# A change to a kernel

A Trainium2 kernel in Tile for eight cores. Each change is traced through the code before it is run; then its result is given, and at the end why.

## The inputs

From the reference program:

~~~python
kernel_name = 'mk_sandwich_d1_jaxref_r8_547120'
~~~

The reference program's inputs, by name, type and shape, before any split over the cores:

~~~text
L0_attn_hidden_states: bfloat16 [1, 1024, 512]
L0_attn_in_proj_w: bfloat16 [18560, 512]
L0_attn_conv_w: bfloat16 [10240, 1, 4]
L0_attn_conv_b: bfloat16 [10240]
L0_attn_dt_bias: bfloat16 [128]
L0_attn_A_log: bfloat16 [128]
L0_attn_D: bfloat16 [128]
L0_attn_norm_w: bfloat16 [8192]
L0_attn_out_proj_w: bfloat16 [512, 8192]
L0_ffn_w_gate: bfloat16 [1376, 512]
L0_ffn_w_up: bfloat16 [1376, 512]
L0_ffn_w_down: bfloat16 [512, 1376]
~~~

## The kernel

This version passes the check below.

~~~python
import numpy as np
import ml_dtypes
import concourse.tile as tile
import concourse.bass as bass
from concourse import mybir
BF = mybir.dt.bfloat16
F32 = mybir.dt.float32
AF = mybir.ActivationFunctionType
OP = mybir.AluOpType
ALL = [list(range(8))]
PSUM = bass.MemoryType.PSUM
EIGHT = ("core_a", "core_b", "hbm")
NC = 8
H = 16
EPS = 1e-5
MAGIC = 12582912.0
NI = 11
NDIAG = (2, 1)
EARLY = [0, 1, 2, 3, 4]
CT_ = 0.5 - 2.0 ** -17
def input_shard_spec():
    return {
        "L0_attn_dt_bias": (EIGHT,),
        "L0_attn_A_log": (EIGHT,),
        "L0_attn_D": (EIGHT,),
        "L0_attn_norm_w": (EIGHT,),
        "L0_attn_out_proj_w": (None, EIGHT),
        "L0_ffn_w_gate": (EIGHT, None),
        "L0_ffn_w_up": (EIGHT, None),
        "L0_ffn_w_down": (EIGHT, None),
    }
def _consts():
    ident = np.eye(128, dtype=np.float32)
    sel = np.zeros((128, 240), np.float32)
    for p in range(128):
        sel[p, 112 + p % 16] = 1.0
    mov = np.zeros((128, 4, 128), np.float32)
    vb = np.zeros((128, 4, 32), np.float32)
    for j in range(4):
        for s in range(3):
            vb[:, j, 12 + s] = 1.0
            for h in range(4):
                mov[32 * j + 4 * s + h, h, :] = 1.0
    pen_s = np.zeros((4, 32, 128), np.float32)
    pen_m = np.zeros((4, 32, 4, 128), np.float32)
    for b in range(32):
        for i in range(4):
            pen_s[:, b, 4 * b + i] = 2.0 ** (36 * i)
            if i < 3:
                pen_m[:, b, :, 4 * b + i] = -(2.0 ** (14 - 36 * (i + 1)))
        pen_m[:, b, :, 0:4 * b] = -(2.0 ** 17)
    cat = np.concatenate([ident, sel, pen_m.reshape(128, 512), vb.reshape(128, 128), pen_s.reshape(128, 128),
                          mov.reshape(128, 512)], axis=1)
    tri = np.triu(np.ones((128, 128), np.float32))
    return cat.astype(ml_dtypes.bfloat16), np.concatenate([tri, np.ones((128, 128), np.float32)], axis=1)
def kernel(tc, ins, outs):
    nc = tc.nc
    v, sc, gp, pe, sy = nc.vector, nc.scalar, nc.gpsimd, nc.tensor, nc.sync
    x_d = ins["L0_attn_hidden_states"]
    w_d = ins["L0_attn_in_proj_w"]
    cw_d = ins["L0_attn_conv_w"]
    cb_d = ins["L0_attn_conv_b"]
    out_d = outs[0]
    cbf, cf32 = _consts()
    cbf_d = nc.inline_tensor(cbf, name="cst_bf")
    cf_d = nc.inline_tensor(cf32, name="cst_f32")
    from contextlib import ExitStack
    with ExitStack() as es:
        P1 = es.enter_context(tc.tile_pool(name="one", bufs=1))
        PW = es.enter_context(tc.tile_pool(name="work", bufs=2))
        PX = es.enter_context(tc.tile_pool(name="px", bufs=5))
        PLm = es.enter_context(tc.tile_pool(name="plm", bufs=8))
        PM = es.enter_context(tc.tile_pool(name="pm", bufs=8, space=PSUM))
        ph1 = ExitStack()
        PB = ph1.enter_context(tc.tile_pool(name="ph1", bufs=1))
        PC = ph1.enter_context(tc.tile_pool(name="cacc", bufs=8))
        def mt():
            return PM.tile([128, 512], F32, name="m", tag="m")
        def tt():
            return mt()[:].bitcast(BF)
        pid = sy.partition_id()
        ET = mybir.EngineType
        ms = ExitStack()
        ms.enter_context(tc.manual_schedule())
        xo = PW.tile([128, 512], BF, name="xo", tag="z")
        sy.dma_start(out=xo[:], in_=x_d[0, bass.ds(pid * 128, 128), :])
        cst = P1.tile([128, 1136], BF, name="cst")
        sc.dma_start(out=cst[:], in_=cbf_d[:, 0:1136])
        ident = cst[:, 0:128]
        sel = cst[:, 128:368]
        pen_m = cst[:, 368:880]
        vbc = cst[:, 880:1008]
        pen_s = cst[:, 1008:1136]
        sm = P1.tile([128, 3, 16], BF, name="sm")
        for i, n in enumerate(("dt_bias", "A_log", "D")):
            sc.dma_start(out=sm[:, i, :], in_=ins["L0_attn_" + n][:].unsqueeze(0).to_broadcast([128, 16]))
        apid = sc.partition_id()
        cwb = PB.tile([128, 10, 4], BF, name="cwb")
        cbb = PB.tile([128, 10], BF, name="cbb")
        for (j0, n, r0) in ((8, 1, apid * 128 + 8192), (9, 1, apid * 128 + 9216), (0, 8, apid * 1024)):
            sc.dma_start(out=cwb[:, j0:j0 + n, :], in_=cw_d[bass.ds(r0, 128 * n), :, :].rearrange("(t p) o k -> p t (o k)", p=128))
            sc.dma_start(out=cbb[:, j0:j0 + n], in_=cb_d[bass.ds(r0, 128 * n)].rearrange("(t p) -> p t", p=128))
        cf = P1.tile([128, 256], F32, name="cf")
        sc.dma_start(out=cf[:], in_=cf_d[:, :])
        tri, ones = cf[:, 0:128], cf[:, 128:256]
        natw = P1.tile([128, 18, 512], BF, name="natw", tag="WgT")
        slot = [0]
        def load_w(row0, n):
            t = natw[:, slot[0]:slot[0] + 2, :]
            slot[0] += 2
            sy.dma_start(out=t[:, 0:n, :], in_=w_d[bass.ds(row0, 128 * n), :].rearrange("(t p) d -> p t d", p=128))
            return t
        nat = {}
        nat["bc"] = natw[:, 16:18, :]
        sy.dma_start(out=nat["bc"][:, 0, :], in_=w_d[bass.ds(pid * 128 + 16384, 128), :])
        sy.dma_start(out=nat["bc"][:, 1, :], in_=w_d[bass.ds(pid * 128 + 17408, 128), :])
        ndt = PW.tile([16, 512], BF, name="ndt", tag="xw")
        sy.dma_start(out=ndt[:], in_=w_d[bass.ds(pid * 16 + 18432, 16), :])
        nat["x0"] = load_w(pid * 1024 + 8192, 2)
        for i in range(1, 4):
            nat["x%d" % i] = load_w(pid * 1024 + 8192 + 256 * i, 2)
        for i in range(4):
            nat["g%d" % i] = load_w(pid * 1024 + 256 * i, 2)
        nwb = PB.tile([128, 8], BF, name="nwb")
        sc.dma_start(out=nwb[:], in_=ins["L0_attn_norm_w"][:].rearrange("(t p) -> p t", p=128))
        def stats(src, n, nm):
            st = PW.tile([128, v.BN_STATS_DIM], F32, name="st" + nm, tag="st")
            mv = PW.tile([128, v.BN_AGGR_DIM], F32, name="mv" + nm, tag="mv")
            v.bn_stats(st[0:n, :], src)
            v.bn_aggr(mv[0:n, :], st[0:n, :])
            return mv
        mhalf = P1.tile([128, 1], F32, name="mhalf")
        v.memset(mhalf[:], -0.5)
        oneb = P1.tile([128, 1], BF, name="oneb")
        v.memset(oneb[:], 1.0)
        def rstd(out, var):
            v.tensor_scalar(out, var, EPS, None, OP.add)
            return gp.tensor_tensor(out, out, mhalf[0:out.shape[0], :], OP.pow)
        mv = stats(xo[:], 128, "a")
        rs = PW.tile([128, 1], F32, name="rs", tag="rs")
        first_pow = rstd(rs[:], mv[:, 1:2])
        ho = PW.tile([128, 512], BF, name="ho", tag="z")
        first_ho = v.tensor_scalar(ho[:], xo[:], mv[:, 0:1], rs[:], OP.subtract, OP.mult)
        pt = tt()
        for k in range(4):
            pe.transpose(pt[:, 128 * k:128 * k + 128], ho[:, 128 * k:128 * k + 128], ident)
        hTm = PW.tile([128, 512], BF, name="hTm", tag="xw")
        first_hTm = v.tensor_copy(hTm[:], pt[:, 0:512])
        hT = PB.tile([128, 8, 512], BF, name="hT")
        with tc.collective(replica_groups=ALL, shared_outs=[hT[:]], sems=1) as cc:
            inc = cc.remote_dma_broadcast_einops(hT[:], hTm[:], remote_sem=cc.sems[0], repeat="R p f -> S p R f")
            cc.wait_inc(cc.sems[0], inc, acquire=[hT[:]])
        hTv = hT[:].rearrange("p r (k t) -> p r k t", k=4)
        cw = P1.tile([128, 10, 4], F32, name="cw")
        cb = P1.tile([128, 10], F32, name="cb")
        nw = P1.tile([128, 8], F32, name="nw")
        smf = P1.tile([128, 3, 16], F32, name="smf")
        DI = P1.tile([128, 16, 128], BF, name="DI")
        vbig = PB.tile([128, 8, 128], BF, name="vbig", tag="dg")
        Dl = P1.tile([128, 16], BF, name="Dl")
        sc.copy(smf[:], sm[:])
        gp.tensor_copy(vbig[:], vbc.unsqueeze(1).to_broadcast([128, 8, 128]))
        WT = PB.tile([128, 18, 4, 128], BF, name="WT")
        def wtrans(src, j, n, eng):
            p = tt()
            for t in range(n):
                for k in range(4):
                    pe.transpose(p[:, (t * 4 + k) * 128:(t * 4 + k + 1) * 128], src[:, t, 128 * k:128 * k + 128], ident)
            dst = WT[:, j:j + n, :, :].rearrange("p a k c -> p (a k c)")
            if eng:
                sc.copy(dst, p[:, 0:n * 512])
            else:
                v.tensor_copy(dst, p[:, 0:n * 512])
        def wx(i, eng):
            wtrans(nat["x%d" % i], 2 * i, 2, eng)
        def wg(i, eng):
            wtrans(nat["g%d" % i], 10 + 2 * i, 2, eng)
        xpre = PB.tile([128, 10, 516], BF, name="xpre")
        halo = PB.tile([128, 10, 3], BF, name="halo")
        v.memset(xpre[:, :, 0:3], 0.0)
        BT = PB.tile([128, 512], BF, name="BT")
        CT = P1.tile([128, 1024], BF, name="CT")
        Btok = P1.tile([128, 8, 128], BF, name="Btok")
        xtok = {}
        Gm = P1.tile([128, 8, 128], BF, name="Gm")
        acc = {}
        def proj(j, hf):
            ps = mt()
            for k in range(4):
                pe.matmul(ps[:], WT[:, j, k, :], hTv[:, 4 * hf:4 * hf + 4, k, :], start=(k == 0), stop=(k == 3))
            return ps
        def UP(j, hf):
            ps = proj(j, hf)
            sc.copy(xpre[:, j, 3:515], ps[:])
        def UC(j, hf, part=(0, 4)):
            k0 = 0 if j >= 8 else NDIAG[hf]
            if part[0] == 0:
                if j >= 8:
                    acc[j, hf] = BT[:] if j == 8 else CT[:, 512 * hf:512 * hf + 512]
                else:
                    acc[j, hf] = PC.tile([128, 512], BF, name="ca", tag="ca")[:]
            a = acc[j, hf]
            for k in range(max(k0, part[0]), part[1]):
                if k == k0:
                    v.tensor_scalar(a, xpre[:, j, k:k + 512], cw[:, j, k:k + 1], cb[:, j:j + 1], OP.mult, OP.add)
                else:
                    v.scalar_tensor_tensor(a, xpre[:, j, k:k + 512], cw[:, j, k:k + 1], a, OP.mult, OP.add)
        WdtT = PB.tile([128, 4, 16], BF, name="WdtT")
        p = tt()
        for k in range(4):
            pe.transpose(p[:, 16 * k:16 * k + 16], ndt[:, 128 * k:128 * k + 128], ident[0:16, 0:16])
        v.tensor_copy(WdtT[:].rearrange("p k c -> p (k c)"), p[:, 0:64])
        wtrans(nat["bc"], 8, 2, 0)
        wx(0, 0)
        Aneg = P1.tile([128, 16], F32, name="Aneg")
        sc.activation(Aneg[:], smf[:, 1, :], AF.Exp)
        v.tensor_scalar(Aneg[:], Aneg[:], -1.0, None, OP.mult)
        wx(1, 1)
        sc.copy(cw[:], cwb[:])
        sc.copy(cb[:], cbb[:])
        pd = mt()
        for c in range(NC):
            for k in range(4):
                pe.matmul(pd[:, 16 * c:16 * c + 16], hTv[:, c, k, :], WdtT[:, k, :], start=(k == 0), stop=(k == 3))
        def small(nm):
            return (P1 if nm in ("dec", "wdt") else PB).tile([128, 128], F32, name=nm)
        def c8(t):
            return t[:].rearrange("p (c h) -> p c h", c=8)
        dtr, dta, dtv, adt = small("dtr"), small("dta"), small("dtv"), small("adt")
        acs, tot, dec, wdt, vv = (small(n) for n in ("acs", "tot", "dec", "wdt", "vv"))
        v.tensor_tensor(c8(dtr), pd[:, 0:128].rearrange("p (c h) -> p c h", c=8),
                        smf[:, 0, :].unsqueeze(1).to_broadcast([128, 8, 16]), OP.add)
        v.tensor_copy(Dl[:], smf[:, 2, :])
        UP(8, 0)
        sc.activation(dta[:], dtr[:], AF.Abs)
        sc.activation(dta[:], dta[:], AF.Exp, scale=-1.0)
        UP(9, 0)
        wx(2, 0)
        UC(8, 0, (0, 2))
        sc.activation(dta[:], dta[:], AF.Ln, bias=1.0)
        v.scalar_tensor_tensor(dtv[:], dtr[:], 0.0, dta[:], OP.max, OP.add)
        v.tensor_tensor(c8(adt), c8(dtv), Aneg[:].unsqueeze(1).to_broadcast([128, 8, 16]), OP.mult)
        v.tensor_scalar(vv[:], dtv[:], 1e-30, None, OP.max)
        UP(0, 0)
        pa = mt()
        pe.matmul(pa[:, 0:128], tri, adt[:], start=True, stop=True)
        pe.matmul(pa[:, 128:256], ones, adt[:], start=True, stop=True)
        sc.activation(vv[:], vv[:], AF.Ln)
        UC(8, 0, (2, 4))
        UP(1, 0)
        wx(3, 1)
        UP(2, 0)
        stat = PB.tile([128, 8, 128], BF, name="stat")
        acs3 = PB.tile([128, 3, 128], BF, name="acs3")
        mov = P1.tile([128, 8, 512], BF, name="mov", tag="gate1")
        for j in range(4):
            sy.dma_start(out=mov[32 * j:32 * j + 12, :, :],
                         in_=cbf_d[32 * j:32 * j + 12, 1136:1648].unsqueeze(1).to_broadcast([12, 8, 512]))
        def split(src, put):
            cur = src
            for s in range(3):
                put(s, cur)
                if s < 2:
                    nb = PW.tile([128, 128], BF, name="nb", tag="nb")
                    nr = PW.tile([128, 128], F32, name="nr", tag="nr")
                    v.tensor_copy(nb[:], cur[:])
                    v.tensor_tensor(nr[:], cur[:], nb[:], OP.subtract)
                    cur = nr
        def put_v(s, cur):
            v.tensor_copy(vbig[:].rearrange("p c (j r) -> p c j r", j=4)[:, :, :, 4 * s:4 * s + 4],
                          cur[:].rearrange("p (c j h) -> p c j h", c=8, j=4))
        def put_a(s, cur):
            v.tensor_copy(acs3[:, s, :].rearrange("p (j c h) -> p c j h", c=8, j=4),
                          cur[:].rearrange("p (c j h) -> p c j h", c=8, j=4))
        v.tensor_copy(acs[:], pa[:, 0:128])
        split(acs, put_a)
        UP(3, 0)
        p = tt()
        for s in range(3):
            pe.transpose(p[:, 128 * s:128 * s + 128], acs3[:, s, :], ident)
        aT = PB.tile([128, 3, 128], BF, name="aT")
        v.tensor_tensor(vv[:], vv[:], acs[:], OP.subtract)
        v.tensor_copy(aT[:].rearrange("p s l -> p (s l)"), p[:, 0:384])
        aD = nc.dram_tensor("aD", [128, 3, 128], BF)
        sy.dma_start(out=aD[:, :, :], in_=aT[:])
        for j in range(4):
            sy.dma_start(out=mov[32 * j + 12:32 * j + 15, :, :].rearrange("s c (h l) -> s (c h) l", h=4),
                         in_=aD[32 * j:32 * j + 32, :, :].rearrange("a s l -> s a l"))
        v.tensor_copy(tot[:], pa[:, 128:256])
        split(vv, put_v)
        v.tensor_tensor(wdt[:], tot[:], acs[:], OP.subtract)
        ub = PB.tile([128, 128], BF, name="ub")
        sc.activation(ub[:], acs[:], AF.Exp)
        sc.activation(dec[:], tot[:], AF.Exp)
        sc.activation(wdt[:], wdt[:], AF.Exp)
        UP(4, 0)
        UC(9, 0)
        p = tt()
        for c in range(NC):
            pe.transpose(p[:, 128 * c:128 * c + 128], vbig[:, c, :], ident)
        v.tensor_copy(stat[:].rearrange("p c s -> p (c s)"), p[:])
        p = tt()
        pe.transpose(p[:, 0:128], ub[:], ident)
        uT = PB.tile([128, 128], BF, name="uT")
        v.tensor_copy(uT[:], p[:, 0:128])
        v.tensor_tensor(wdt[:], wdt[:], dtv[:], OP.mult)
        uD = nc.dram_tensor("uD", [128, 128], BF)
        sy.dma_start(out=uD[:, :], in_=uT[:])
        UP(5, 0)
        UC(0, 0)
        UP(6, 0)
        UC(1, 0)
        Ls = {}
        lastf = [None, None, None]
        def act(out, src, f):
            if lastf[0] != f:
                lastf[0], lastf[2] = f, lastf[1]
            if lastf[2] is None:
                lastf[1] = sc.activation(out, src, f)
            else:
                with tc.issue_after(lastf[2].ins):
                    lastf[1] = sc.activation(out, src, f)
        def decay(c):
            es_ = [mt() for _ in range(4)]
            Ls[c] = PLm.tile([128, 16, 128], BF, name="L", tag="L")
            for j, e in enumerate(es_):
                q = slice(32 * j, 32 * j + 32)
                pe.matmul(e[:], pen_s[q, :], pen_m[q, :], start=True, stop=False, tile_position=(32 * j, 0))
            for j, e in enumerate(es_):
                pe.matmul(e[:], stat[32 * j:32 * j + 15, c, :], mov[32 * j:32 * j + 15, c, :],
                          start=False, stop=True, tile_position=(32 * j, 0))
            for j, e in enumerate(es_):
                act(Ls[c][:, 4 * j:4 * j + 4, :].rearrange("p h l -> p (h l)"), e[:], AF.Exp)
        gp.tensor_tensor(DI[:], ident.unsqueeze(1).to_broadcast([128, 16, 128]),
                         Dl[:].unsqueeze(2).to_broadcast([128, 16, 128]), OP.mult)
        mx = max(NDIAG)
        dg = PB.tile([128, 8, mx, 128], BF, name="dg", tag="dg")
        for j in range(8):
            for k in range(mx):
                gp.tensor_scalar(dg[:, j, k, :], ident, cw[:, j, k:k + 1], None, OP.mult)
        def silu(out, src):
            return act(out, src, AF.Silu)
        def BC(hf):
            o = 512 * hf
            silu(BT[:], BT[:])
            silu(CT[:, o:o + 512], CT[:, o:o + 512])
            p = tt()
            for c in range(4):
                pe.transpose(p[:, 128 * c:128 * c + 128], BT[:, 128 * c:128 * c + 128], ident)
            v.tensor_copy(Btok[:, 4 * hf:4 * hf + 4, :].rearrange("p c s -> p (c s)"), p[:, 0:512])
            pg = mt()
            for c in range(4):
                q = o + 128 * c
                pe.matmul(pg[:, 128 * c:128 * c + 128], BT[:, 128 * c:128 * c + 128], CT[:, q:q + 128], start=True, stop=True)
            v.tensor_copy(Gm[:, 4 * hf:4 * hf + 4, :].rearrange("p c s -> p (c s)"), pg[:])
        def XT(c):
            hf, o = c // 4, 128 * (c % 4)
            nd = NDIAG[hf]
            xtok[c] = PX.tile([128, 1024], BF, name="xt", tag="xt")
            for g in range(2):
                ps = mt()
                for jj in range(4):
                    j = 4 * g + jj
                    q = slice(128 * jj, 128 * jj + 128)
                    pe.matmul(ps[:, q], acc[j, hf][:, 128 * (c % 4):128 * (c % 4) + 128], ident, start=True, stop=(nd == 0))
                    for k in range(nd):
                        pe.matmul(ps[:, q], xpre[:, j, o + k:o + k + 128], dg[:, j, k, :], start=False, stop=(k == nd - 1))
                silu(xtok[c][:, 512 * g:512 * g + 512], ps[:])
        gates = [None, None]
        def GT(j, hf):
            if gates[hf] is None:
                gates[hf] = P1.tile([128, 8, 512], BF, name="gate%d" % hf, tag="gate%d" % hf)
            ps = proj(10 + j, hf)
            silu(gates[hf][:, j, :], ps[:])
        WoT = P1.tile([128, 8, 512], BF, name="WoT")
        won = []
        wonb = P1.tile([128, 8, 512], BF, name="wonb", tag="gate0")
        def WOL():
            for i in range(4):
                won.append(wonb[:, 2 * i:2 * i + 2, :])
                sy.dma_start(out=won[i].rearrange("p a b -> p (a b)"), in_=ins["L0_attn_out_proj_w"][128 * i:128 * i + 128, :])
        def WO(jj):
            p = tt()
            for a in range(2):
                j = 2 * jj + a
                for i in range(4):
                    pe.transpose(p[:, (4 * a + i) * 128:(4 * a + i + 1) * 128],
                                 won[i].rearrange("p a b -> p (a b)")[:, 128 * j:128 * j + 128], ident)
            for a in range(2):
                j = 2 * jj + a
                v.tensor_scalar(WoT[:, j, :], p[:, 512 * a:512 * a + 512], nw[:, j:j + 1], None, OP.mult)
        recv = [P1.tile([128, 514], BF, name="recv%d" % c) for c in range(NC)]
        cus, states, zs, sqs = {}, {}, {}, {}
        def h64(ap):
            return ap.rearrange("p (h e) -> p h e", e=64)
        def CL(c):
            cus[c] = PW.tile([128, 16, 128], BF, name="cu", tag="cu")
            sy.dma_start(out=cus[c][:].rearrange("p h l -> p (h l)"),
                         in_=uD[16 * c:16 * c + 16, :].rearrange("h l -> (h l)").unsqueeze(0).to_broadcast([128, 2048]))
        def MC(c):
            M = Ls[c]
            v.tensor_tensor(M[:], M[:], Gm[:, c, :].unsqueeze(1).to_broadcast([128, 16, 128]), OP.mult)
            if c > 0:
                cu = cus[c]
                v.tensor_tensor(cu[:], cu[:], CT[:, 128 * c:128 * c + 128].unsqueeze(1).to_broadcast([128, 16, 128]), OP.mult)
        def ST(c):
            if c >= NC - 1:
                return
            xw = PW.tile([128, 1024], BF, name="xw", tag="xw")
            gp.tensor_tensor(h64(xw[:]), h64(xtok[c][:]),
                             wdt[:, 16 * c:16 * c + 16].unsqueeze(2).to_broadcast([128, 16, 64]), OP.mult)
            new = PW.tile([128, 1024], BF, name="state", tag="state")
            if c > 0:
                sd = P1.tile([128, 1024], BF, name="sd", tag="sd")
                gp.tensor_tensor(h64(sd[:]), h64(states[c - 1][:]),
                                 dec[:, 16 * c:16 * c + 16].unsqueeze(2).to_broadcast([128, 16, 64]), OP.mult)
            for g in range(2):
                s5 = slice(512 * g, 512 * g + 512)
                pS = mt()
                pe.matmul(pS[:], Btok[:, c, :], xw[:, s5], start=True, stop=True)
                if c > 0:
                    v.tensor_tensor(new[:, s5], pS[:], sd[:, s5], OP.add)
                else:
                    v.tensor_copy(new[:, s5], pS[:])
            states[c] = new
        def Y(c):
            hf, cq = c // 4, c % 4
            M = Ls[c]
            z = PW.tile([128, 8, 128], BF, name="z", tag="z")
            sq = P1.tile([128, 8, 128], BF, name="sq", tag="sq")
            zs[c], sqs[c] = z, sq
            for g in range(2):
                py = mt()
                for jj in range(4):
                    for b in range(2):
                        h = 8 * g + 2 * jj + b
                        o = py[64 * b:64 * b + 64, 128 * jj:128 * jj + 128]
                        xh = xtok[c][:, 64 * h:64 * h + 64]
                        pe.matmul(o, xh, M[:, h, :], start=True, stop=False)
                        pe.matmul(o, xh, DI[:, h, :], start=False, stop=(c == 0))
                        if c > 0:
                            pe.matmul(o, states[c - 1][:, 64 * h:64 * h + 64], cus[c][:, h, :], start=False, stop=True)
                v.tensor_tensor(z[:, 4 * g:4 * g + 4, :], py[:].rearrange("p (j l) -> p j l", j=4),
                                gates[hf][:, 4 * g:4 * g + 4, 128 * cq:128 * cq + 128], OP.mult)
                sc.activation(sq[:, 4 * g:4 * g + 4, :].rearrange("p j l -> p (j l)"), py[:], AF.Square)
        def OPJ(c):
            z, sq = zs[c], sqs[c]
            ob, os = mt(), mt()
            for j in range(8):
                pe.matmul(ob[:], z[:, j, :], WoT[:, j, :], start=(j == 0), stop=(j == 7))
            for j in range(8):
                pe.matmul(os[:, 0:1], sq[:, j, :], oneb[:], start=(j == 0), stop=(j == 7))
            snd = PW.tile([128, 514], BF, name="snd", tag="snd")
            sc.copy(snd[:, 0:512], ob[:])
            v.tensor_copy(snd[:, 512:513], os[:, 0:1])
            v.tensor_tensor(snd[:, 513:514], os[:, 0:1], snd[:, 512:513], OP.subtract)
            with tc.collective(replica_groups=ALL, shared_outs=[recv[c][:]], sems=1) as cc:
                inc = cc.remote_dma_broadcast_einops(recv[c][:], snd[:], remote_sem=cc.sems[0],
                                                     rearrange="R (S t) e -> S (R t) e")
                cc.wait_inc(cc.sems[0], inc, acquire=[recv[c][:]])
        WgT = P1.tile([128, 8, 8, 172], BF, name="WgT", tag="WgT")
        WdT = P1.tile([128, NI, 8, 64], BF, name="WdT")
        WgTf = WgT[:].rearrange("p a r c -> p a (r c)")
        n1, n2 = [], []
        def FWL():
            for nm in ("L0_ffn_w_gate", "L0_ffn_w_up"):
                t = PW.tile([128, 2, 512], BF, name="n1", tag="cu")
                sy.dma_start(out=t[:, 0, :], in_=ins[nm][0:128, :])
                sy.dma_start(out=t[0:44, 1, :], in_=ins[nm][128:172, :])
                n1.append(t)
            t = PW.tile([64, 1376], BF, name="n2", tag="state")
            sy.dma_start(out=t[:], in_=ins["L0_ffn_w_down"][:, :])
            n2.append(t)
        wgs = [P1.tile([128, 4, 172], BF, name="wgs%d" % a, tag=("sd", "sq")[a]) for a in range(2)]
        wds = PW.tile([128, NI, 64], BF, name="wds", tag="z")
        def FW(a):
            p = tt()
            if a < 2:
                for k in range(4):
                    pe.transpose(p[:, 172 * k:172 * k + 128], n1[a][:, 0, 128 * k:128 * k + 128], ident)
                    pe.transpose(p[:, 172 * k + 128:172 * k + 172], n1[a][0:44, 1, 128 * k:128 * k + 128], ident[0:44, 0:44])
                v.tensor_copy(wgs[a][:].rearrange("p k c -> p (k c)"), p[:, 0:688])
            else:
                v.memset(wds[96:128, 10, :], 0.0)
                for i in range(NI):
                    w = 128 if i < 10 else 96
                    src = n2[0][:, 128 * i:128 * i + w]
                    pe.transpose(p[0:w, 64 * i:64 * i + 64], src, ident[0:64, 0:64])
                v.tensor_copy(wds[:, 0:10, :].rearrange("p i c -> p (i c)"), p[:, 0:640])
                v.tensor_copy(wds[0:96, 10, :], p[0:96, 640:704])
        def FWX():
            with tc.collective(replica_groups=ALL, shared_outs=[WgT[:], WdT[:]], sems=3) as cc:
                for i, (o, w) in enumerate(((WgT[:, 0:4, :, :], wgs[0]), (WgT[:, 4:8, :, :], wgs[1]), (WdT[:], wds))):
                    n = cc.remote_dma_broadcast_einops(o, w[:], remote_sem=cc.sems[i], repeat="R p a c -> S p a R c")
                    cc.wait_inc(cc.sems[i], n, acquire=[o])
        def halo_out():
            gp.tensor_copy(halo[:], xpre[:, :, 512:515])
            gp.tensor_copy(xpre[:, :, 0:3], halo[:])
        WOL()
        FWL()
        wg(0, 0)
        UC(2, 0)
        decay(0)
        UP(7, 0)
        wg(1, 0)
        UC(3, 0)
        wg(2, 0)
        decay(1)
        UC(4, 0)
        wg(3, 0)
        UC(5, 0)
        sc.copy(nw[:], nwb[:])
        decay(2)
        UC(6, 0)
        decay(3)
        UC(7, 0)
        ms.close()
        FW(0)
        FW(1)
        FW(2)
        FWX()
        WO(0)
        WO(1)
        WO(2)
        WO(3)
        CL(1)
        CL(2)
        BC(0)
        GT(0, 0)
        XT(0)
        MC(0)
        ST(0)
        GT(1, 0)
        XT(1)
        GT(2, 0)
        XT(2)
        MC(1)
        ST(1)
        GT(3, 0)
        XT(3)
        halo_out()
        GT(4, 0)
        GT(5, 0)
        UP(8, 1)
        GT(6, 0)
        UP(9, 1)
        GT(7, 0)
        for c in range(4, 8):
            decay(c)
        Y(0)
        UC(8, 1)
        UP(0, 1)
        UC(9, 1)
        UP(1, 1)
        OPJ(0)
        MC(2)
        ST(2)
        UC(0, 1)
        UP(2, 1)
        Y(1)
        CL(3)
        UC(1, 1)
        UP(3, 1)
        OPJ(1)
        MC(3)
        ST(3)
        UC(2, 1)
        UP(4, 1)
        Y(2)
        CL(4)
        UC(3, 1)
        UP(5, 1)
        OPJ(2)
        UP(6, 1)
        UC(4, 1)
        UP(7, 1)
        Y(3)
        CL(5)
        OPJ(3)
        UC(5, 1)
        UC(6, 1)
        UC(7, 1)
        BC(1)
        XT(4)
        GT(0, 1)
        MC(4)
        ST(4)
        GT(1, 1)
        XT(5)
        GT(2, 1)
        MC(5)
        GT(3, 1)
        ST(5)
        GT(4, 1)
        GT(5, 1)
        XT(6)
        GT(6, 1)
        GT(7, 1)
        Y(4)
        CL(6)
        XT(7)
        MC(6)
        ST(6)
        OPJ(4)
        ph1.close()
        PL = es.enter_context(tc.tile_pool(name="tail", bufs=1, reuse_waits="tile"))
        PL2 = es.enter_context(tc.tile_pool(name="tail2", bufs=2, reuse_waits="tile"))
        LATE = [c for c in range(NC) if c not in EARLY]
        xr = PL.tile([128, 2, 512], BF, name="xr")
        NE = len(EARLY)
        for c in range(NC):
            i, r = (0, 16 * c) if c < NE else (1, 16 * (c - NE))
            sy.dma_start(out=xr[r:r + 16, i, :], in_=x_d[0, bass.ds(pid * 16 + 128 * c, 16), :])
        Y(5)
        CL(7)
        OPJ(5)
        MC(7)
        T = {}
        def TA(cs, xres, nm):
            n = 16 * len(cs)
            po = mt()
            pq = mt()
            for i, c in enumerate(cs):
                st = sel[:, 112 - 16 * i:112 - 16 * i + n]
                pe.matmul(po[0:n, :], st, recv[c][:, 0:512], start=(i == 0), stop=(i == len(cs) - 1))
            for i, c in enumerate(cs):
                st = sel[:, 112 - 16 * i:112 - 16 * i + n]
                pe.matmul(pq[0:n, 0:2], st, recv[c][:, 512:514], start=(i == 0), stop=(i == len(cs) - 1))
            mv = stats(po[0:n, :], n, "o" + nm)
            f = PL.tile([128, 1], F32, name="f" + nm)
            q = PL.tile([128, 2], F32, name="q" + nm)
            v.tensor_scalar(q[0:n, :], pq[0:n, 0:2], EPS / 8192.0, EPS * EPS / 2.0, OP.mult, OP.add)
            v.scalar_tensor_tensor(f[0:n, :], q[0:n, 0:1], q[0:n, 1:2], mv[0:n, 1:2], OP.add, OP.add)
            gp.tensor_tensor(f[0:n, :], f[0:n, :], mhalf[0:n, :], OP.pow)
            x1 = PL.tile([128, 512], F32, name="x1" + nm)
            v.tensor_scalar(x1[0:n, :], po[0:n, :], mv[0:n, 0:1], f[0:n, :], OP.subtract, OP.mult)
            v.tensor_tensor(x1[0:n, :], x1[0:n, :], xres, OP.add)
            mv2 = stats(x1[0:n, :], n, "p" + nm)
            r2 = PL.tile([128, 1], F32, name="r2" + nm)
            rstd(r2[0:n, :], mv2[0:n, 1:2])
            h2 = PL.tile([128, 512], BF, name="h2" + nm)
            v.tensor_scalar(h2[0:n, :], x1[0:n, :], mv2[0:n, 0:1], r2[0:n, :], OP.subtract, OP.mult)
            p = tt()
            for k in range(4):
                pe.transpose(p[:, n * k:n * k + n], h2[0:n, 128 * k:128 * k + 128], ident[0:n, 0:n])
            hT2 = PL.tile([128, 4, n], BF, name="hT2" + nm)
            v.tensor_copy(hT2[:].rearrange("p k t -> p (k t)"), p[:, 0:4 * n])
            T[nm] = (n, x1, hT2)
        def TB(nm):
            n, x1, hT2 = T[nm]
            iq = PL.tile([128, NI, n], BF, name="iq" + nm)
            T[nm] = (n, x1, iq)
            per = 512 // n
            ng = -(-NI // per)
            per = -(-NI // ng)
            for i0 in range(0, NI, per):
                ni = min(per, NI - i0)
                pgt, put = mt(), mt()
                for (ps, a) in ((pgt, 0), (put, 4)):
                    for i in range(ni):
                        w = 128 if i0 + i < 10 else 96
                        for k in range(4):
                            pe.matmul(ps[0:w, n * i:n * i + n], WgTf[:, a + k, 128 * (i0 + i):128 * (i0 + i) + w],
                                      hT2[:, k, :], start=(k == 0), stop=(k == 3))
                spans = [(0, ni, 128)] if i0 + ni < NI else [(0, ni - 1, 128), (ni - 1, ni, 96)]
                sgt = PL2.tile([128, 512], F32, name="sg" + nm, tag="sg")
                clt = PL2.tile([128, 512], F32, name="cl" + nm, tag="cl")
                for (b, e, w) in spans:
                    cs_ = slice(b * n, e * n)
                    sg, cl = sgt[0:w, cs_], clt[0:w, cs_]
                    sc.activation(sg, pgt[0:w, cs_], AF.Silu, scale=1.0 / 128.0)
                    v.tensor_tensor(sg, sg, put[0:w, cs_], OP.mult)
                    v.tensor_scalar(cl, sg, -CT_, CT_, OP.max, OP.min)
                    v.tensor_tensor(sg, sg, cl, OP.subtract)
                    v.tensor_scalar(sg, sg, 127.0, -128.0, OP.min, OP.max)
                    v.tensor_scalar(iq[0:w, i0 + b:i0 + e, :].rearrange("p i t -> p (i t)"), sg, MAGIC, -MAGIC, OP.add, OP.add)
        def TC(cs, nm):
            n, x1, iq = T[nm]
            pdn = mt()
            for i in range(NI):
                w = 128 if i < 10 else 96
                pe.matmul(pdn[0:n, :], iq[0:w, i, :], WdT[0:w, i, :, :].rearrange("p r c -> p (r c)"),
                          start=(i == 0), stop=(i == NI - 1))
            dn = PL.tile([128, 512], F32, name="dn" + nm)
            cl = PL2.tile([128, 512], F32, name="cl" + nm, tag="cl")
            v.tensor_scalar(cl[0:n, :], pdn[0:n, :], -CT_ / 128.0, CT_ / 128.0, OP.max, OP.min)
            v.tensor_tensor(dn[0:n, :], pdn[0:n, :], cl[0:n, :], OP.subtract)
            v.tensor_scalar(dn[0:n, :], dn[0:n, :], 128.0, 127.0, OP.mult, OP.min)
            v.tensor_scalar(dn[0:n, :], dn[0:n, :], -128.0, MAGIC, OP.max, OP.add)
            v.tensor_scalar(dn[0:n, :], dn[0:n, :], -MAGIC, None, OP.add)
            mv3 = stats(dn[0:n, :], n, "d" + nm)
            r3 = PL.tile([128, 1], F32, name="r3" + nm)
            rstd(r3[0:n, :], mv3[0:n, 1:2])
            v.tensor_scalar(dn[0:n, :], dn[0:n, :], mv3[0:n, 0:1], r3[0:n, :], OP.subtract, OP.mult)
            yo = PL.tile([n, 512], BF, name="yo" + nm)
            v.tensor_tensor(yo[:], dn[0:n, :], x1[0:n, :], OP.add)
            fin = PL.tile([n, 8, 512], BF, name="fin" + nm, tag="fin")
            with tc.collective(replica_groups=ALL, shared_outs=[fin[:]], sems=1) as cc:
                inc = cc.remote_dma_broadcast_einops(fin[:], yo[:], remote_sem=cc.sems[0], repeat="R p f -> S p R f")
                cc.wait_inc(cc.sems[0], inc, acquire=[fin[:]])
            for i, c in enumerate(cs):
                sy.dma_start(out=out_d[0, 128 * c:128 * c + 128, :].rearrange("(r t) d -> t r d", r=8),
                             in_=fin[16 * i:16 * i + 16, :, :])
        TA(EARLY, xr[0:16 * NE, 0, :], "e")
        Y(6)
        OPJ(6)
        TB("e")
        Y(7)
        OPJ(7)
        TC(EARLY, "e")
        TA(LATE, xr[0:128 - 16 * NE, 1, :], "l")
        TB("l")
        TC(LATE, "l")
~~~

## The check

Each version is built for the chip and then run in the instruction-level simulator with its race detector on. The run must end, and the outputs must be finite and agree with the reference within bounds. A version can fail by a data race, a semaphore race, a deadlock, NaN or inf, wrong values, a read of memory that it has not written, or a refusal by the build. The simulator fills memory that was never written with NaN and refuses most reads of bytes that still belong to an earlier tile. Tile gives a tile its slot at its first write; tiles of one tag take their slots in the order in which the code first writes them, while other ready work may be reordered; a deadlock over slots is found when the kernel is built.

## Change 1, to the kernel above

~~~diff
--- before.py
+++ after.py
@@ -403,23 +403,23 @@
             if c > 0:
                 cu = cus[c]
                 v.tensor_tensor(cu[:], cu[:], CT[:, 128 * c:128 * c + 128].unsqueeze(1).to_broadcast([128, 16, 128]), OP.mult)
-        def ST(c):
-            if c >= NC - 1:
-                return
-            xw = PW.tile([128, 1024], BF, name="xw", tag="xw")
-            gp.tensor_tensor(h64(xw[:]), h64(xtok[c][:]),
+        xws, sds = {}, {}
+        def SA(c):
+            xws[c] = PW.tile([128, 1024], BF, name="xw", tag="xw")
+            gp.tensor_tensor(h64(xws[c][:]), h64(xtok[c][:]),
                              wdt[:, 16 * c:16 * c + 16].unsqueeze(2).to_broadcast([128, 16, 64]), OP.mult)
+        def SD(c):
+            sds[c] = P1.tile([128, 1024], BF, name="sd", tag="sd")
+            gp.tensor_tensor(h64(sds[c][:]), h64(states[c - 1][:]),
+                             dec[:, 16 * c:16 * c + 16].unsqueeze(2).to_broadcast([128, 16, 64]), OP.mult)
+        def SB(c):
             new = PW.tile([128, 1024], BF, name="state", tag="state")
-            if c > 0:
-                sd = P1.tile([128, 1024], BF, name="sd", tag="sd")
-                gp.tensor_tensor(h64(sd[:]), h64(states[c - 1][:]),
-                                 dec[:, 16 * c:16 * c + 16].unsqueeze(2).to_broadcast([128, 16, 64]), OP.mult)
             for g in range(2):
                 s5 = slice(512 * g, 512 * g + 512)
                 pS = mt()
-                pe.matmul(pS[:], Btok[:, c, :], xw[:, s5], start=True, stop=True)
+                pe.matmul(pS[:], Btok[:, c, :], xws[c][:, s5], start=True, stop=True)
                 if c > 0:
-                    v.tensor_tensor(new[:, s5], pS[:], sd[:, s5], OP.add)
+                    v.tensor_tensor(new[:, s5], pS[:], sds[c][:, s5], OP.add)
                 else:
                     v.tensor_copy(new[:, s5], pS[:])
             states[c] = new
@@ -515,57 +515,67 @@
         decay(3)
         UC(7, 0)
         ms.close()
+        es.enter_context(tc.manual_schedule(engines={ET.Pool, ET.SP}))
         FW(0)
         FW(1)
         FW(2)
+        CL(1)
+        CL(2)
+        BC(0)
+        XT(0)
+        SA(0)
         FWX()
+        MC(0)
+        XT(1)
+        SA(1)
         WO(0)
         WO(1)
         WO(2)
         WO(3)
-        CL(1)
-        CL(2)
-        BC(0)
         GT(0, 0)
-        XT(0)
-        MC(0)
-        ST(0)
         GT(1, 0)
-        XT(1)
+        SB(0)
+        SD(1)
+        XT(2)
+        SA(2)
         GT(2, 0)
-        XT(2)
         MC(1)
-        ST(1)
-        GT(3, 0)
         XT(3)
         halo_out()
+        UP(8, 1)
+        SB(1)
+        UP(9, 1)
+        GT(3, 0)
         GT(4, 0)
         GT(5, 0)
-        UP(8, 1)
+        UC(8, 1)
         GT(6, 0)
-        UP(9, 1)
+        UC(9, 1)
         GT(7, 0)
-        for c in range(4, 8):
-            decay(c)
         Y(0)
-        UC(8, 1)
+        SD(2)
+        SB(2)
+        SA(3)
+        decay(4)
+        MC(2)
+        OPJ(0)
         UP(0, 1)
-        UC(9, 1)
+        UC(0, 1)
         UP(1, 1)
-        OPJ(0)
-        MC(2)
-        ST(2)
-        UC(0, 1)
-        UP(2, 1)
+        decay(5)
         Y(1)
         CL(3)
+        SD(3)
+        SB(3)
         UC(1, 1)
+        UP(2, 1)
+        OPJ(1)
+        decay(6)
+        MC(3)
+        UC(2, 1)
         UP(3, 1)
-        OPJ(1)
-        MC(3)
-        ST(3)
-        UC(2, 1)
         UP(4, 1)
+        decay(7)
         Y(2)
         CL(4)
         UC(3, 1)
@@ -574,34 +584,43 @@
         UP(6, 1)
         UC(4, 1)
         UP(7, 1)
+        UC(5, 1)
+        BC(1)
+        GT(0, 1)
         Y(3)
         CL(5)
-        OPJ(3)
-        UC(5, 1)
+        GT(1, 1)
         UC(6, 1)
         UC(7, 1)
-        BC(1)
+        OPJ(3)
         XT(4)
-        GT(0, 1)
+        SA(4)
+        SD(4)
         MC(4)
-        ST(4)
-        GT(1, 1)
+        GT(2, 1)
         XT(5)
-        GT(2, 1)
-        MC(5)
+        SA(5)
         GT(3, 1)
-        ST(5)
+        SB(4)
         GT(4, 1)
         GT(5, 1)
-        XT(6)
+        SD(5)
         GT(6, 1)
         GT(7, 1)
         Y(4)
         CL(6)
+        XT(6)
+        SB(5)
+        SA(6)
+        SD(6)
+        MC(5)
+        OPJ(4)
         XT(7)
+        Y(5)
+        CL(7)
+        SB(6)
         MC(6)
-        ST(6)
-        OPJ(4)
+        OPJ(5)
         ph1.close()
         PL = es.enter_context(tc.tile_pool(name="tail", bufs=1, reuse_waits="tile"))
         PL2 = es.enter_context(tc.tile_pool(name="tail2", bufs=2, reuse_waits="tile"))
@@ -611,10 +630,6 @@
         for c in range(NC):
             i, r = (0, 16 * c) if c < NE else (1, 16 * (c - NE))
             sy.dma_start(out=xr[r:r + 16, i, :], in_=x_d[0, bass.ds(pid * 16 + 128 * c, 16), :])
-        Y(5)
-        CL(7)
-        OPJ(5)
-        MC(7)
         T = {}
         def TA(cs, xres, nm):
             n = 16 * len(cs)
@@ -701,12 +716,13 @@
             for i, c in enumerate(cs):
                 sy.dma_start(out=out_d[0, 128 * c:128 * c + 128, :].rearrange("(r t) d -> t r d", r=8),
                              in_=fin[16 * i:16 * i + 16, :, :])
+        Y(6)
+        MC(7)
         TA(EARLY, xr[0:16 * NE, 0, :], "e")
-        Y(6)
         OPJ(6)
-        TB("e")
         Y(7)
         OPJ(7)
+        TB("e")
         TC(EARLY, "e")
         TA(LATE, xr[0:128 - 16 * NE, 1, :], "l")
         TB("l")
~~~

### Trace

1. Hunks in order.
   - Hunk 1 splits `ST` into `SA` (Pool writes `xw`), `SD` (Pool writes `sd`) and `SB` (matmul, DVE writes `state`), handed on through `xws`, `sds` and `states`. Tags: `xw` (2 slots), `sd` (1), `state` (2), `m` (8).
   - Hunk 2 enters `tc.manual_schedule(engines={ET.Pool, ET.SP})` on `es`, moves `FWX` behind `BC(0)`/`XT(0)`/`SA(0)`, spreads `decay(4..7)`, and brings `UP/UC(8,1)` and `UP/UC(9,1)` forward.
   - Hunk 3 reorders chunks 3 to 6, with `BC(1)` and `GT(0,1)` before `Y(3)` and `Y(5)`, `CL(7)`, `OPJ(5)` before `ph1.close()`.
   - Hunk 4 removes those calls and `MC(7)` from after the `xr` loads.
   - Hunk 5 puts `Y(6)`, `MC(7)` before `TA(EARLY)`, and `TB("e")` after `OPJ(7)`.

2. Names in the split. `SB(c)` reads `xws[c]`, and `sds[c]` for c > 0. Calls run `SA(0), SA(1), SB(0), SD(1), SA(2), SB(1), SD(2), SB(2), SA(3), SD(3), SB(3)`, then `SA(4), SD(4), SA(5), SB(4), SD(5), SB(5), SA(6), SD(6), SB(6)`. Each key is set before it is read, and each `SD(c)` follows `SB(c-1)`. The old early return at c = 7 is matched by no `SA(7)` or `SB(7)`. The Pool operands are SBUF tiles, legal because no PSUM is touched.

3. Could Pool, now in program order, wait on a slot freed only by later Pool work? Tag `xw` is written as ndt, hTm, xw0, xw1, xw2 and so on. `SA(2)` needs `SB(0)`, `SA(3)` needs `SB(1)`, `SA(4)` needs `SB(2)`, `SA(5)` needs `SB(3)`, `SA(6)` needs `SB(4)`; all stand earlier. Tag `sd` has one slot: wgs0, sd1 to sd6. `SD(1)` needs `FWX` to have sent wgs0, and it has been issued before. `SD(c)` needs `SB(c-1)` to have read the old tile, also earlier. No Pool cycle arises from these two tags.

4. Tag `state`: n2, state0, state1 and so on over two slots. state2 replaces state0, whose readers are `SD(1)` and `Y(1)`. `SB(2)` stands before `Y(1)`: does it block? The waiting instruction is `v.tensor_tensor(new...)` on DVE, and DVE and PE are outside `engines={ET.Pool, ET.SP}`, so `Y(1)` may go ahead.
   - `Y(1)` needs state0, xt1, `cus[1]`, the multiplied `Ls[1]` and gate0, none of which need state2.
   - Its `sq` slot needs `OPJ(0)`; its z slot needs wds released by `FWX`.
   - The next Pool reader of state2 is `SD(3)`, after `Y(1)`.

5. Do the PSUM slots allow that overtaking? The two `pS` tiles of `SB(2)` can be held, leaving 6 of 8 slots of `m`. Before `Y(1)` come `decay(4)` (4 tiles), `OPJ(0)` (2), `UP(0,1)`, `UP(1,1)`, `decay(5)` (4), each freed by ACT or DVE reads that need no state2. Six slots suffice for four at a time.

6. Later state slots. state3 replaces state1 and needs `SD(2)` and `Y(2)`; `SB(3)` stands before `Y(2)`, the same shape as step 4. `Y(2)` needs `OPJ(1)` for `sq`; `decay(6)` and `decay(7)` take 4 banks each with 6 free. state4 needs `SD(3)`, `Y(3)`; state5 needs `SD(4)`, `Y(4)`; state6 needs `SD(5)`, `Y(5)`. All of these precede their `SB`. The `OPJ(1)` send follows `SD(3)`, which needs state2 and hence `Y(1)`; `Y(1)` needs only `OPJ(0)`, so any sends on Pool stay acyclic.

7. SP in program order. `CL(1)` and `CL(2)` need the `cu` slots of the two n1 tiles, read by `FW(0)` and `FW(1)` above. `CL(3)` follows `Y(1)`, `CL(4)` `Y(2)`, `CL(5)` `Y(3)`, `CL(6)` `Y(4)`, `CL(7)` `Y(5)`; each frees the slot needed. The `xr` loads wait for ph1 memory; would they block a needed `CL(7)`? It now stands before `ph1.close()`, so only output DMAs follow them.

8. Halo and half switch. `XT(3)` reads `xpre[:, j, o + k:...]`; `halo_out()` follows it and precedes `UP(8,1)`, the first write of half 1. `UC(8,1)` rewrites `BT` after `BC(0)`'s transposes and matmuls read it. `UC(9,1)` fills `CT[:, 512:]`, while `MC(1..3)` read columns below 512. `BC(1)` follows both. Data orders hold, and Tile adds the waits.

9. `XT(4)` needs `acc[j,1]` for j = 0..7: `UC(0..5,1)` come before `BC(1)`, `UC(6,1)` and `UC(7,1)` before `OPJ(3)`. The 8 `ca` slots are freed by `XT(0..3)`. xt5 takes xt0's slot after `SA(0)` and `Y(0)`; xt6 and xt7 follow `Y(1)` and `Y(2)`.

10. Shared tags. gate0 belongs first to `wonb`, read by `WO(0..3)`, all before `GT(0,0)`. gate1 belongs first to `mov`, last read in `decay(7)`, before `GT(0,1)`. WgT follows natw, last read by `wg(3,0)`. `FWX` needs wgs and wds from `FW`, above it.

11. ACT ordering through `act`. Function runs are Exp (`decay(0..3)`), Silu (`BC(0)` to `GT(7,0)`), Exp (`decay(4..7)`), Silu from `BC(1)`. No Silu call falls among `decay(4..7)`, and every `issue_after` edge points backward, to the last activation of the run before. `decay(7)` needs its last `L` slot of 8 and PSUM, neither waiting on a later Silu.

12. Upper chunks. `Y(4)` follows `MC(4)` and all `GT(j,1)`. `Y(5)` follows `MC(5)`, with `sq` freed by `OPJ(4)`. `Y(6)` follows `MC(6)` and `OPJ(5)`. `Y(7)` follows `MC(7)`, `SB(6)` and `OPJ(6)`. No consumer meets an unscaled `Ls` or `cu`.

13. Tail. `TA(EARLY)` puts Pool `pow` ahead of `OPJ(6)`. It needs recv0 to recv4, whose sends on every core stand before `TA`; no core waits for a peer's later send. `TA(LATE)` needs recv5 to recv7, sent before `TC(EARLY)`. fin of "l" waits for the "e" output DMAs on SP, which are earlier. `TB("e")` uses hT2 kept in `T`.

14. Does anything depend on Pool program order for correctness? The Trainium skill's GPSIMD page warns that consecutive Pool instructions do not order the eight cores. `halo` is copied out and back on the same partitions, and Tile's dependencies remain in force under the changed scheduling. The new context closes on `es` after the tail pools; whether `engines=` is accepted is not shown by the printed lines, though `ET` is already defined. No SBUF tile grows.

15. Weighing: no certain fault was found. The riskiest access is the `new` write of `SB(2)` and `SB(3)`, blocked until a later `Y`; it closes because `engines={ET.Pool, ET.SP}` leaves PE and DVE free and `SD(3)` stands after `Y(1)`. The likeliest residual fault is a deadlock. The forecast is a pass.

Verdict before the run: it passes the check (chance of passing: 78 in 100).

### Result

The version passed the check.

## Why change 1 passed

A near version deadlocked:

~~~text
concourse.bass_interp.DeadlockException: Deadlock detected!
Tile cu_1128 (needed by I-1129, InstDMACopy from kernel.py::398) is waiting for a slot of tag 'cu' (without tag= or offset=, a tile's tag is its name) of pool 'work' (bufs=2); all of that tag's slots are held by cu_661, cu_663.
Tile gate0_719 (needed by I-725, InstActivation from kernel.py::322) is waiting for a slot of tag 'gate0' (without tag= or offset=, a tile's tag is its name) of pool 'one' (bufs=1); all of that tag's slots are held by wonb_464.
[cut]
~~~

From that version to this one:

~~~diff
--- before.py
+++ after.py
@@ -527,7 +527,11 @@
         FWX()
         MC(0)
-        GT(0, 0)
         XT(1)
         SA(1)
+        WO(0)
+        WO(1)
+        WO(2)
+        WO(3)
+        GT(0, 0)
         GT(1, 0)
         SB(0)
@@ -549,12 +553,8 @@
         UC(9, 1)
         GT(7, 0)
-        WO(0)
-        WO(1)
         Y(0)
         SD(2)
         SB(2)
         SA(3)
-        WO(2)
-        WO(3)
         decay(4)
         MC(2)
~~~

The fragile place is the one slot of tag `gate0`, held first by `wonb`. `silu(gates[hf][:, j, :], ps[:])` in `GT(0, 0)` can write only after the transposes of all four `WO` calls have read `wonb`. The passing order puts `WO(0)` to `WO(3)` before `GT(0, 0)`, so their `tt()` tiles come earlier in tag `m`.

The near version put `GT(0, 0)` to `GT(7, 0)` first. Each holds one `m` bank until its `silu` runs: eight tiles on eight slots. `WO(0)` comes later in that tag and, likely, found no bank; `WO(2)` and `WO(3)` stood behind `Y(0)`'s two `py` tiles as well. The rule is the stated one for Tile: tiles of one tag get slots in the order the code first writes them, so free scheduling of PE cannot lift `WO` past them.

The message names `gate0_719` waiting on `wonb_464`. The other line printed, `cu_1128`, is likely `CL(3)`: both `cu` slots are held, and `Y(1)`, which frees one, lies behind the same stall. The message is cut, and the part printed has no line for tag `m`, so the bank step comes from the code.

On a chip. No chip run of this version is shown, and a pass in the simulator leaves that open.

The trace in hindsight. The forecast was right. Step 10 decided it: `wonb` "read by `WO(0..3)`, all before `GT(0,0)`" is exactly what the near version broke, though the step did not add that eight `GT` banks would starve `WO`. Step 15 called the blocked `new` write riskiest; step 4's slot count for it recounts correctly, as do the `cu`, `xw`, `sd` and `xt` counts.

Steps 4 and 14 rested on the unseen working of `manual_schedule(engines=...)`. The pass settles that the build accepts it and that no slot cycle arises in `state`, `cu` or `m`.

To carry over. When calls that fill a shared tag are reordered, check that every reader of the tag's earlier tile can still get its own slots: here all `WO` calls must stand before `GT` tiles fill the eight `m` banks.
